# A change to a kernel

A Trainium2 kernel in raw Bass. Each change is traced through the code before it is run; then its result is given, and at the end why.

## The inputs

From the reference program:

~~~python
kernel_name = 'mk_gnn_preln_d4_gnn_r32_d9e126'
~~~

The reference program's inputs, by name, type and shape:

~~~text
x: float32 [3125, 16]
src: int32 [100000]
dst: int32 [100000]
edge_attr_16: float32 [100000, 16]
edge_type_8: int32 [100000]
edge_weight: float32 [100000]
L0_gnn_edge_emb: float32 [8, 256]
L0_gnn_w_ih: float32 [48, 16]
L0_gnn_w_hh: float32 [48, 16]
L0_gnn_b_ih: float32 [48]
L0_gnn_b_hh: float32 [48]
L1_gnn_W_msg: float32 [16, 256]
L1_gnn_b_msg: float32 [256]
L1_gnn_W_attn: float32 [16, 256]
L1_gnn_b_attn: float32 [256]
L2_gnn_w0: float32 [16, 128]
L2_gnn_b0: float32 [128]
L2_gnn_w1: float32 [128, 128]
L2_gnn_b1: float32 [128]
L2_gnn_w2: float32 [128, 128]
L2_gnn_b2: float32 [128]
L2_gnn_w3: float32 [128, 16]
L2_gnn_b3: float32 [16]
L3_gnn_W1: float32 [64, 32]
L3_gnn_b1: float32 [64]
L3_gnn_W2: float32 [16, 64]
L3_gnn_b2: float32 [16]
~~~

## The kernel

This version passes the check below. Parts that the changes do not touch are left out, as marked.

~~~python
from contextlib import ExitStack
import concourse.bass as bass
from concourse import mybir
ALU = mybir.AluOpType
ACT = mybir.ActivationFunctionType
AX = mybir.AxisListType
F32 = mybir.dt.float32
I32 = mybir.dt.int32
BF16 = mybir.dt.bfloat16
FP16 = mybir.dt.float16
P = 128
N, E, D = 3125, 100000, 16
NB = -(-N // P)
NP = NB * P
# ... lines 15 to 17 left out
SC = EC // NS
TB = 8
NT = -(-2 * ((E + NB * (2 * P - 1)) // (2 * P)) // (2 * TB)) * 2 * TB
# ... lines 21 to 28 left out
KP = len(PARTS) * K17
BT = 8
NT2 = -(-(E // P + NB * NB) // (2 * BT)) * 2 * BT
SLOTS2 = NT2 * P
WIDTH_SLOTS = 32
# ... lines 34 to 39 left out
    def sb(name, shape, dt=F32):
        return ctx.enter_context(nc.sbuf_tensor(f"{stage}_{name}", shape, dt))
    def ps(name, shape, dt=F32):
        return ctx.enter_context(nc.psum_tensor(f"{stage}_{name}", shape, dt))
    def sem(name):
        made = nc.alloc_semaphore(f"{stage}_{name}")
        ctx.callback(PAST.append, made)
        return made
# ... lines 48 to 54 left out
def record_keys(nc, a, m):
    with ExitStack() as ctx:
        sb, ps, sem = makers(nc, ctx, "rec")
# ... lines 58 to 73 left out
        def _(sp):
# ... lines 75 to 88 left out
            sp.dma_start(whole, hole[:, None, :].to_broadcast([P, NT // 32, 32 * REC])).then_inc(holes_s, 16)
            sp.dma_start(m.slots2[0:SLOTS2, :].rearrange("(p c n) k -> p c (n k)", p=P, n=64),
                         hole2[:, :, :].rearrange("p n k -> p (n k)")[:, None, :].to_broadcast([P, NT2 // 64, 128])).then_inc(holes_s, 16)
# ... lines 92 to 103 left out
        def _(dve):
# ... lines 105 to 118 left out
            nc.vector.tensor_single_scalar(tmp2_i[:, :], dst_i[:, :], P - 1, ALU.bitwise_and).then_inc(mid, 1)
# ... lines 120 to 128 left out
            nc.vector.tensor_single_scalar(tmp2_i[:, :], src_i[:, :], P - 1, ALU.bitwise_and).then_inc(mid, 1)
# ... lines 130 to 134 left out
            nc.vector.scalar_tensor_tensor(edges[:, :, FIELDS + TIX], src_i[:, :], 8.0, typ_i[:, :], ALU.mult, ALU.add).then_inc(rec, 1)
# ... lines 136 to 154 left out
        def _(act):
            for c in range(4):
                act.wait_ge(feat_in, 16 * (c + 1))
                nc.scalar.copy(edges[:, c * SC:(c + 1) * SC, 0:D],
                               feat[:, :].rearrange("p (c d) -> p c d", d=D)).then_inc(feat_free, 1)
def histogram(nc, m):
    with ExitStack() as ctx:
        sb, ps, sem = makers(nc, ctx, "hist")
        hot_lo, hot_slo = sb("hot_lo", [EP, 2, NS, P], BF16), sb("hot_slo", [EP, 2, NS, P], BF16)
        hot_hi, hot_shi = sb("hot_hi", [EP, 2, NS, NB], BF16), sb("hot_shi", [EP, 2, NS, NB], BF16)
        by_dst, by_src, small = ps("by_dst", [NB, NS * P]), ps("by_src", [NB, P]), ps("small", [P, 512])
# ... lines 166 to 172 stand in the diff
        used_d = [sem("used_d0"), sem("used_d1")]
        used_s = [sem("used_s0"), sem("used_s1")]
        counted, step, mm, root_s = sem("counted"), sem("step"), sem("mm"), sem("root_s")
        block = ctx.enter_context(nc.Block())
        def column(t, s):
            return t[:, :].rearrange("p (j s) -> p j s", j=NS)[:, :, bass.ds(s, 1)]
        def one_hots(eng, lo, hi, lo_f, hi_f, s, h):
            eng.tensor_tensor(lo[:, h], column(lo_f, s).to_broadcast([EP, NS, P]),
                              m.iota_row[0:EP, None, :].to_broadcast([EP, NS, P]), ALU.is_equal)
            return eng.tensor_tensor(hi[:, h], column(hi_f, s).to_broadcast([EP, NS, NB]),
                                     m.iota_row[0:EP, None, 0:NB].to_broadcast([EP, NS, NB]), ALU.is_equal)
        @block.vector
        def _(dve):
# ... lines 186 to 197 left out
            nc.vector.tensor_tensor_scan(incl[:, :], one[:, :], tot[:, :], 0.0, ALU.mult, ALU.add).then_inc(step, 1)
            nc.vector.tensor_tensor(deg[:, :], tot[:, :], by_src[:, :], ALU.add).then_inc(step, 1)
# ... lines 200 to 204 left out
            nc.vector.tensor_scalar(tiles[:, :], tiles_i[:, 1:2], 2.0, None, ALU.mult).then_inc(step, 1)
# ... lines 206 to 210 left out
            nc.vector.scalar_tensor_tensor(m.first[:, 0, :], start[:, 0:1].to_broadcast([NB, P]), float(P), incl[:, :],
                                           ALU.mult, ALU.add).then_inc(step, 1)
# ... lines 213 to 215 left out
            nc.vector.tensor_scalar(past[:, :], m.iota_tiles[0:NB, :], start[:, 1:2], None, ALU.is_ge).then_inc(step, 1)
            dve.wait_ge(step, 16)
            nc.vector.scalar_tensor_tensor(m.blk_hot[:, :], m.iota_tiles[0:NB, :], start[:, 0:1], past[:, :], ALU.is_ge,
                                           ALU.subtract)
            dve.wait_ge(mm, 2)
            h = NT // 2
            nc.vector.tensor_scalar(blk_f[:, :].rearrange("o (a t) -> o a t", a=2), blk_ps[:, :, 0:h], float(NB - 1), None,
# ... lines 223 to 229 stand in the diff
        @block.scalar
        def _(act):
            act.wait_ge(step, 19)
            nc.scalar.activation(m.dis[:, :], root[:, :], ACT.Sqrt).then_inc(root_s, 1)
        @block.tensor
        def _(pe):
            for ap in (by_dst[:, :], by_src[:, :]):
                nc.tensor.matmul(ap, m.zero_row[0:1, 0:NB], m.zero_row[0:1, 0:ap.shape[1]], start=True, stop=True,
                                 skip_group_check=True)
            for h in range(2):
                pe.sem_inc(used_d[h], 1)
                pe.sem_inc(used_s[h], 1)
            with pe.Fori(0, SC // 2) as i:
                for h in range(2):
                    pe.wait_ge(hot_d[h], i + 1)
                    for j in range(NS):
                        last = nc.tensor.matmul(by_dst[:, j * P:(j + 1) * P], hot_hi[:, h, j, :], hot_lo[:, h, j, :],
                                                start=False, stop=True, skip_group_check=True)
                    last.then_inc(used_d[h], 1)
                    pe.wait_ge(hot_s[h], i + 1)
                    for j in range(NS):
                        last = nc.tensor.matmul(by_src[:, :], hot_shi[:, h, j, :], hot_slo[:, h, j, :],
                                                start=False, stop=True, skip_group_check=True)
# ... lines 253 to 256 left out
            pe.sem_inc(counted, 1)
            pe.wait_ge(step, 8)
            nc.tensor.matmul(small[0:NB, 0:1], m.above[0:NB, 0:NB], tiles[:, :], start=True, stop=True)
            nc.tensor.matmul(small[:, 64:64 + NB], deg[:, :], m.ident[0:NB, 0:NB], start=True, stop=True).then_inc(mm, 1)
# ... lines 261 to 265 left out
def rank_and_scatter(nc, m):
    with ExitStack() as ctx:
        sb, ps, sem = makers(nc, ctx, "rank")
        pair = lambda n: [sem(n + "0"), sem(n + "1")]
# ... lines 270 to 285 left out
        turns = SC // 2
# ... lines 287 to 290 left out
        def _(sp):
            with sp.Fori(0, turns) as i:
                for h in range(2):
                    sp.wait_ge(row_used[h], i + 1)
                    sp.dma_start(key_row[:, h], key_rows[bass.ds(2 * i + h, 1)].to_broadcast([EP, NS, EP])).then_inc(row_in[h], 16)
                    sp.dma_start(hi_row[:, h], hi_rows[bass.ds(2 * i + h, 1)].to_broadcast([NB, NS, EP])).then_inc(row_in[h], 16)
        @block.vector
        def _(dve):
            for h in range(2):
                dve.sem_inc(row_used[h], 1)
# ... lines 301 to 310 left out
            def place(i, h):
# ... lines 312 to 318 left out
                nc.vector.tensor_tensor(picked[:, :, :], found[h][:, :, :], hot_lo[:, h], ALU.mult).then_inc(chain, 1)
# ... lines 320 to 326 left out
                nc.vector.tensor_single_scalar(pos[:, 2, :], pos[:, 0, :], P - 1, ALU.bitwise_and).then_inc(chain, 1)
# ... lines 328 to 340 left out
        def _(act):
            act.wait_ge(seeded, 1)
            with act.Fori(0, turns) as i:
                for h in range(2):
                    s = 2 * i + h
                    act.wait_ge(counted[1 - h], i + 1 + h)
                    nc.scalar.copy(next_sb[:, h], next_ps[:, :]).then_inc(state[h], 1)
                    act.wait_ge(sent[h], i * 64 + 16)
                    nc.scalar.copy(staged[:, h], edges[:, :, bass.ds(s, 1), :].rearrange("p j o k -> p j (o k)")).then_inc(rec_in[h], 1)
        @block.tensor
        def _(pe):
            nc.tensor.matmul(next_ps[:, :], m.ident[0:NB, 0:NB], m.first[:, :, :].rearrange("p j l -> p (j l)"),
                             start=True, stop=True, skip_group_check=True).then_inc(seeded, 1)
# ... lines 354 to 384 left out
        sb, ps, sem = makers(nc, ctx, "wts")
        zeroed, loaded, marks, step, all_in, spread = sem("zeroed"), sem("loaded"), sem("marks"), sem("step"), sem("all_in"), sem("spread")
# ... lines 387 to 451 left out
def unpack(nc, m):
    with ExitStack() as ctx:
        sb, ps, sem = makers(nc, ctx, "un")
# ... lines 455 to 458 left out
        kept, step, part_s, turned_s, out_s = sem("kept"), sem("step"), sem("part_s"), sem("turned_s"), sem("out_s")
# ... lines 460 to 464 left out
        def _(sp):
            def turn(q, h):
# ... lines 467 to 472 left out
        def _(dve):
            nc.vector.tensor_copy(m.ident_bf[:, :], m.ident[:, :]).then_inc(step, 1)
            def turn(q, h):
# ... lines 476 to 490 left out
        def _(pe):
            pe.wait_ge(step, 1)
            def turn(q, h):
# ... lines 494 to 501 left out
        def _(act):
            def turn(q, h):
# ... lines 504 to 517 left out
        sb, ps, sem = makers(nc, ctx, "seg")
# ... lines 519 to 523 left out
        near, flags, saved, reread, back_s, step = sem("near"), sem("flags"), sem("saved"), sem("reread"), sem("back_s"), sem("step")
# ... lines 525 to 574 left out
def bucket_order(nc, m):
    part = NT // 8
    turns, wide = NT // 32, 32 * NB
    with ExitStack() as ctx:
        sb, ps, sem = makers(nc, ctx, "bo")
        src_i, hi_i, lo_i = (sb(n, [P, NT], I32) for n in ("src_i", "hi_i", "lo_i"))
        real, hi, hot = sb("real", [P, NT]), sb("hi", [P, NT]), sb("hot", [P, NT, NB], BF16)
# ... lines 582 to 589 left out
        rec_s, row_s, kept = sem("rec_s"), sem("row_s"), sem("kept")
# ... lines 591 to 663 left out
        def _(pe):
# ... lines 665 to 679 left out
            for c in range(8):
                for d in range(c + 1):
                    mask = later if d == c else ones
                    nc.tensor.matmul(base_ps[:, c * NB:(c + 1) * NB], mask[0:part, 0:part], cnt[:, d, :], start=d == 0, stop=False,
                                     skip_group_check=True)
                if c == 0:
# ... lines 686 to 688 left out
                    nc.tensor.matmul(small[:, 3 * NB:4 * NB], ones_f[:, :], tiles[:, :], start=True, stop=True,
                                     skip_group_check=True).then_inc(sums_s, 1)
# ... lines 691 to 721 left out
def bucket_table(nc, m):
    with ExitStack() as ctx:
        sb, ps, sem = makers(nc, ctx, "bt")
        iota, past = sb("iota", [NB, NT2]), sb("past", [NB, 2, NT2], BF16)
        mark, mark_bf, row = sb("mark", [NB, 1]), sb("mark_bf", [NB, 1], BF16), sb("row", [1, NB * NB])
# ... lines 727 to 729 left out
        iota_s, mark_s, past_s, used, step, saved, row_in, ended = map(sem, names)
# ... lines 731 to 778 left out
def adjacency(nc, m):
    total = NT2 // BT
    with ExitStack() as ctx:
        sb, ps, sem = makers(nc, ctx, "adj")
        rec, fld = sb("rec", [P, NT2, 2]), sb("fld", [P, 5, NT2])
        part, rest = sb("part", [P, NT2], BF16), sb("rest", [P, NT2])
        iota16, zeros = sb("iota16", [P, P], FP16), sb("zeros", [P, 512])
        now = sb("now", [P, 2, 5, BT])
        hot, heavy = sb("hot", [P, 2, BT, P], BF16), sb("heavy", [P, 2, BT, 3, P], BF16)
        whole = sb("whole", [P, GROUPS, 512])
        sums = ps("sums", [P, 8 * 512])
        names = ("rec_in", "step", "now_s", "hot_s", "done", "evac", "copied", "cleared")
        rec_in, step, now_s, hot_s, done, evac, copied, cleared = map(sem, names)
# ... lines 792 to 807 left out
        def _(dve):
# ... lines 809 to 825 left out
            def turn(q, h):
                n = 2 * q + h
                wait(dve, done, (n - 1) * BT)
                nc.vector.tensor_copy(now[:, h, :, :], fld[:, :, bass.ds(n * BT, BT)]).then_inc(now_s, 1)
# ... lines 830 to 839 left out
        def _(act):
            act.wait_ge(cleared, 1)
            def strip(s):
                _, until = nc.values_load_multi_w_load_instructions(m.marks[0:1, bass.ds(s, 1), :].rearrange("o s k -> o (s k)"),
                                                                    engines=[mybir.EngineType.Activation], min_val=0, max_val=NT2)
                for k in range(GROUPS):
# ... lines 846 to 848 left out
                    nc.scalar.copy(whole[:, k, :], sums[:, k * 512:(k + 1) * 512]).then_inc(copied, 1)
                    act.wait_ge(copied, GROUPS * s + k + 1)
                    nc.scalar.copy(sums[:, k * 512:(k + 1) * 512], zeros[:, :]).then_inc(evac, 1 if k < GROUPS - 1 else 2)
# ... lines 852 to 855 left out
        def _(pe):
            clear(nc, m, sums[:, :]).then_inc(evac, 8)
            def turn(q, h):
                n = 2 * q + h
                _, at = nc.values_load_multi_w_load_instructions(
                    m.table[0:1, bass.ds(n * BT, BT), :].rearrange("o t k -> o (t k)"), engines=[mybir.EngineType.PE], min_val=0,
                    max_val=(WIDTH_SLOTS - 1) * P)
# ... lines 863 to 875 left out
def normalise(nc, m, stage):
    with ExitStack() as ctx:
        sb, ps, sem = makers(nc, ctx, stage)
        mean, var, sq, eps = sb("mean", [P, NB]), sb("var", [P, NB]), sb("sq", [P, NB, D]), sb("eps", [P, 1])
        step, var_s, root_s = sem("step"), sem("var_s"), sem("root_s")
# ... lines 881 to 883 left out
        def _(dve):
# ... lines 885 to 887 left out
            nc.vector.tensor_scalar(mean[:, :], mean[:, :], 1.0 / D, None, ALU.mult).then_inc(step, 1)
            dve.wait_ge(step, 2)
            nc.vector.tensor_tensor(m.h[:, :, :], m.x[:, :, :], mean[:, :, None].to_broadcast(wide), ALU.subtract).then_inc(step, 1)
            dve.wait_ge(step, 3)
            nc.vector.tensor_tensor(sq[:, :, :], m.h[:, :, :], m.h[:, :, :], ALU.mult).then_inc(step, 1)
# ... lines 893 to 897 left out
            nc.vector.tensor_tensor(m.h[:, :, :], m.h[:, :, :], var[:, :, None].to_broadcast(wide), ALU.mult).then_inc(step, 1)
# ... lines 899 to 904 left out
def type_table(nc, m):
    with ExitStack() as ctx:
        sb, ps, sem = makers(nc, ctx, "typ")
# ... lines 908 to 916 left out
        def _(act):
            act.wait_ge(one, 1)
            act.wait_ge(turned_s, 1)
            nc.scalar.copy(m.ht[0:D, :], turned[:, :]).then_inc(rows_s, 1)
# ... lines 921 to 923 left out
    with ExitStack() as ctx:
        sb, ps, sem = makers(nc, ctx, "tab")
# ... lines 926 to 929 left out
        def _(pe):
            for b in range(NB):
                last = nc.tensor.matmul(table[:, b * P:(b + 1) * P], m.ht[0:D, b * P:(b + 1) * P], m.emb[:, :], start=True,
                                        stop=True, skip_group_check=True)
            last.then_inc(made, 1)
        @block.scalar
        def _(act):
            act.wait_ge(made, 1)
            nc.scalar.copy(prod[:, :], table[:, :]).then_inc(out_s, 1)
# ... lines 939 to 942 left out
                         prod[:, :].rearrange("q (b c) -> q b c", b=NB)).then_inc(saved, 16)
            sp.wait_ge(saved, 16)
def slot_field(m, t0, n, k):
    return m.fields[:, bass.ds(t0, n), k]
# ... lines 947 to 954 stand in the diff
        w = min(512, cols - c)
        last = nc.tensor.matmul(ap[:, c:c + w], m.zero_row[0:1, 0:rows], m.zero_row[0:1, 0:w], start=True, stop=True,
                                skip_group_check=True)
    return last
def aggregate_typed(nc, m):
    with ExitStack() as ctx:
        sb, ps, sem = makers(nc, ctx, "at")
        pair = lambda n: [sem(n + "0"), sem(n + "1")]
        idx, hot = sb("idx", [P, 2, TB], I32), sb("hot", [P, 2, TB, P])
        ring, extra = sb("ring", [P, 2, TB, D]), sb("extra", [P, 2, TB, 2])
        sums = ps("sums", [P, 512])
        idx_s, hot_s, used = pair("idx_s"), pair("hot_s"), pair("used")
        gathered = [pair("gathered0"), pair("gathered1")]
# ... lines 968 to 970 left out
        def _(dve):
            with dve.Fori(0, IT) as i:
                for h in range(2):
                    t0 = (2 * i + h) * TB
                    dve.wait_ge(used[h], i + 1)
                    nc.vector.tensor_copy(idx[:, h, :], slot_field(m, t0, TB, TIX)).then_inc(idx_s[h], 1)
                    nc.vector.tensor_copy(extra[:, h, :, 0], slot_field(m, t0, TB, WGT))
                    nc.vector.tensor_tensor(hot[:, h], slot_field(m, t0, TB, LO)[:, :, None].to_broadcast([P, TB, P]),
                                            m.iota_row[:, None, :].to_broadcast([P, TB, P]), ALU.is_equal).then_inc(hot_s[h], 1)
            for h in range(2):
                dve.wait_ge(used[h], IT + 1)
            nc.vector.tensor_copy(m.sums[:, :, :], sums[:, 0:NB * 20].rearrange("q (b c) -> q b c", b=NB)).then_inc(done, 1)
        @block.gpsimd
        def _(pool):
            with pool.Fori(0, IT) as i:
                for h in range(2):
                    pool.wait_ge(idx_s[h], i + 1)
                    pool.sem_inc(m.pool_passed, 1)
                    for j in range(TB):
                        pool.indirect_dma_start(ring[:, h, j, :], None, m.typed,
                                                bass.IndirectOffsetOnAxis(ap=idx[:, h, j:j + 1], axis=0)
                                                ).then_inc(gathered[h][j // (TB // 2)], 16)
        @block.tensor
        def _(pe):
            clear(nc, m, sums[:, :])
            for h in range(2):
                pe.sem_inc(used[h], 1)
            with pe.Fori(0, IT) as i:
                for h in range(2):
                    t0 = (2 * i + h) * TB
                    pe.wait_ge(hot_s[h], i + 1)
# ... lines 1002 to 1008 stand in the diff
                                                stop=True, skip_group_check=True)
                    last.then_inc(used[h], 1)
def gru(nc, m):
    with ExitStack() as ctx:
        sb, ps, sem = makers(nc, ctx, "gru")
# ... lines 1014 to 1018 left out
        def _(pe):
            for b in range(NB):
                last = nc.tensor.transpose(turned[:, b * P:(b + 1) * P], m.sums[:, b, 0:D], m.ident[:, :])
# ... lines 1022 to 1028 left out
    with ExitStack() as ctx:
        sb, ps, sem = makers(nc, ctx, "gat")
# ... lines 1031 to 1033 left out
        made, act_s, step = sem("made"), sem("act_s"), sem("step")
# ... lines 1035 to 1052 left out
        def _(dve):
            dve.wait_ge(act_s, 1)
            nc.vector.tensor_tensor(hn[:, :, :], rz[:, :, 0:D], gv[:, :, 3 * D:4 * D], ALU.mult).then_inc(step, 1)
# ... lines 1056 to 1060 left out
            nc.vector.tensor_scalar(safe[:, :], m.sums[:, :, D], 2.0, None, ALU.add).then_inc(step, 1)
# ... lines 1062 to 1064 left out
            nc.vector.scalar_tensor_tensor(safe[:, :], safe[:, :], -1.0, pos[:, :], ALU.add, ALU.mult).then_inc(step, 1)
            dve.wait_ge(step, 7)
            nc.vector.tensor_scalar(safe[:, :], safe[:, :], 1.0, None, ALU.add).then_inc(step, 1)
            nc.vector.tensor_tensor(tmp[:, :, :], tmp[:, :, :], rz[:, :, D:2 * D], ALU.mult).then_inc(step, 1)
# ... lines 1069 to 1073 left out
            nc.vector.tensor_tensor(m.dinv[:, :], safe[:, :], pos[:, :], ALU.mult).then_inc(step, 1)
def mt_block(t, b):
    return t[:, b * P:(b + 1) * P]
HB = 4
# ... lines 1078 to 1090 left out
def wait(eng, sem, value):
    if not isinstance(value, int) or value > 0:
        eng.wait_ge(sem, value)
# ... lines 1094 to 1096 left out
def gather(nc, m, pool, table, idx, ring, idx_s, gathered, tiles, turns):
    with pool.Fori(0, turns) as i:
        for h in range(2):
            pool.wait_ge(idx_s, 2 * i + h + 1)
            pool.sem_inc(m.pool_passed, 1)
            for j in range(tiles):
                part = gathered[h][j * len(gathered[h]) // tiles]
                pool.indirect_dma_start(ring[:, h, j, :], None, table,
                                        bass.IndirectOffsetOnAxis(ap=idx[:, h, j:j + 1], axis=0)).then_inc(part, 16)
def attention_rows(nc, m):
    with ExitStack() as ctx:
        sb, ps, sem = makers(nc, ctx, "ar")
        row, rest = sb("row", [P, NB, W40]), sb("rest", [P, NB, D])
        step, saved = sem("step"), sem("saved")
# ... lines 1111 to 1117 left out
        def _(sp):
            sp.wait_ge(step, 4)
            sp.dma_start(m.node40.rearrange("(b q) d -> q b d", q=P), row[:, :, :]).then_inc(saved, 16)
# ... lines 1121 to 1129 left out
def segment_max(nc, m):
    with ExitStack() as ctx:
        sb, ps, sem = makers(nc, ctx, "mx")
        idx, ring = sb("idx", [P, 2, HB], I32), sb("ring", [P, 2, HB, W40])
        src_t, src_w = sb("src_t", [3 * D, 2, 512], BF16), sb("src_w", [P, 2, 512])
        feat, far, hot = sb("feat", [KP, 2, 512], BF16), sb("far", [P, 2, 512]), sb("hot", [P, 2, HB, P])
# ... lines 1136 to 1139 left out
        names = ("idx_s", "src_s", "src_t_s", "wide_s", "src_w_s", "net_s", "logit_s", "run_s", "back_s", "run_e_s", "hot_s",
                 "best_s", "kept", "cleared", "held")
        (idx_s, src_s, src_t_s, wide_s, src_w_s, net_s, logit_s, run_s, back_s, run_e_s, hot_s, best_s, kept, cleared,
         held) = map(sem, names)
# ... lines 1144 to 1146 left out
        def _(sp):
            far_rows = m.far_row.rearrange("(c n) -> c n", n=512)
            feats = m.feat_t.rearrange("k (c n) -> k c n", n=512)
            def load(q, h):
                n = 2 * q + h
                wait(sp, run_s, n - 1)
                sp.dma_start(far[:, h], far_rows[bass.ds(n, 1)].to_broadcast([P, 512])).then_inc(loaded[h], 16)
                sp.dma_start(feat[:, h], feats[:, bass.ds(n, 1), :].rearrange("k o n -> k (o n)")).then_inc(loaded[h], 16)
            batches(sp, HT, 3, 1, load)
        @block.gpsimd
        def _(pool):
            gather(nc, m, pool, m.node40, idx, ring, idx_s, gathered, HB, HT // 2)
        @block.vector
        def _(dve):
            def indices(n, h):
                nc.vector.tensor_copy(idx[:, h, :], slot_field(m, n * HB, HB, SRC)).then_inc(idx_s, 1)
# ... lines 1163 to 1169 stand in the diff
            def turn(q, h):
                n = 2 * q + h
                if inside(n + 2):
                    dve.wait_ge(held, n + 1)
# ... lines 1174 to 1177 left out
                nc.vector.tensor_tensor(logit[:, :, :], net[:, :, :], src_w[:, :, :], ALU.mult).then_inc(logit_s, 1)
# ... lines 1179 to 1184 left out
                one_hot(nc, m, LOE, n, hot[:, h]).then_inc(hot_s, 1)
                if inside(n - 1):
                    keep(n - 1)
            nc.vector.memset(m.top[:, :, :], 0.0).then_inc(cleared, 1)
            dve.wait_ge(cleared, 1)
# ... lines 1190 to 1194 left out
        def _(act):
            def sources(q, h):
                n = 2 * q + h
                act.wait_ge(src_s, n + 1)
                nc.scalar.copy(src_t[:, h], src_ps[:, :]).then_inc(src_t_s, 1)
                nc.scalar.copy(m.held[:, bass.ds(n * HB, HB), :], ring[:, h, :, 0:D]).then_inc(held, 1)
            def widened(n):
                act.wait_ge(wide_s, n + 1)
                wait(act, logit_s, n)
                nc.scalar.copy(src_w[:, :, :], wide[:, :, :]).then_inc(src_w_s, 1)
            def turn(q, h):
# ... lines 1206 to 1209 left out
                for k in range(2):
                    act.wait_ge(back_s, 2 * n + k + 1)
                    nc.scalar.copy(run_e[:, h, 2 * k:2 * k + 2, :], back[k][:, :, :]).then_inc(run_e_s, 1)
# ... lines 1213 to 1216 left out
        def _(pe):
            def sources(q, h):
                n = 2 * q + h
                pe.wait_ge(gathered[h][0], (q + 1) * 16 * HB)
                wait(pe, src_t_s, n)
                pe.sem_inc(m.pe_passed, 1)
# ... lines 1223 to 1237 left out
            def turn(q, h):
# ... lines 1239 to 1251 left out
                wait(pe, kept, 2 * n)
# ... lines 1253 to 1260 left out
            batches(pe, HT, 1, 1, turn)
def split_top(nc, m):
    with ExitStack() as ctx:
        sb, ps, sem = makers(nc, ctx, "spt")
        step = sem("step")
# ... lines 1266 to 1275 left out
def soft_sums(nc, m):
    turns, sets = NT // 2, 3
    with ExitStack() as ctx:
        sb, ps, sem = makers(nc, ctx, "sm")
        feat, low = sb("feat", [KP, 2, 512], BF16), sb("low", [P, 2, 512], FP16)
        hot_t, hot = sb("hot_t", [P, 2, 512], BF16), sb("hot", [P, 2, HB, P])
# ... lines 1282 to 1293 stand in the diff
            low_rows = m.low_row.rearrange("(c n) -> c n", n=512)
            feats = m.feat_t.rearrange("k (c n) -> k c n", n=512)
            for n in range(HT):
                h = n % 2
                if n >= 2:
                    sp.wait_ge(net_s, 2 * n - 2)
                    sp.wait_ge(hot_t_s, n - 1)
                sp.dma_start(low[:, h], low_rows[n:n + 1].to_broadcast([P, 512])).then_inc(loaded[h], 16)
                sp.dma_start(feat[:, h], feats[:, n, :]).then_inc(loaded[h], 16)
                if n == 1:
                    sp.dma_start(rec2[:, :, :], m.rec2_dram).then_inc(order_in, 16)
                    sp.dma_start(row2[:, :], m.row2_dram).then_inc(order_in, 16)
        @block.gpsimd
        def _(pool):
            pool.wait_ge(order_in, 32)
            for t in range(NT):
                pool.indirect_dma_start(m.slots2, bass.IndirectOffsetOnAxis(ap=row2[:, t:t + 1], axis=0),
                                        rec2[:, t, :], None).then_inc(ordered, 16)
            pool.wait_ge(ordered, 16 * NT)
# ... lines 1313 to 1315 left out
        def _(dve):
# ... lines 1317 to 1322 left out
            def spread_hot(n):
                if n >= 2:
                    dve.wait_ge(sums_s, 2 * n - 2)
                one_hot(nc, m, LO, n, hot[:, n % 2]).then_inc(hot_s, 1)
            def enter(r):
                k = r % sets
                src = m.held[:, 2 * r:2 * r + 2, :][:, :, :, None].to_broadcast([P, 2, D, D])
                dve.wait_ge(net_s, r + 1)
                nc.vector.tensor_tensor(four(net_a[k][:, :, :]), four(net_a[k][:, :, :]), src, ALU.mult).then_inc(arg_s, 1)
                nc.vector.tensor_tensor(four(net_m[k][:, :, :]), four(net_m[k][:, :, :]), src, ALU.mult).then_inc(mess_s, 1)
            def weigh(r):
# ... lines 1334 to 1350 stand in the diff
            enter(1)
            weigh(0)
            for r in range(turns):
                if r % 2 == 0 and r + 2 < turns:
                    far_hot(r // 2 + 1)
                if r + 2 < turns:
# ... lines 1357 to 1375 stand in the diff
                    pe.wait_ge(loaded[h], (n // 2 + 1) * 32)
                if r >= sets:
                    pe.wait_ge(both_s, r - sets + 1)
                for j in range(2):
                    c = (2 * (r % 2) + j) * P
                    f = feat[:, h, c:c + P]
                    nc.tensor.matmul(net_a[k][:, j, :], f, m.w6[:, 256:512], start=j == 0, stop=False, skip_group_check=True)
                    last = nc.tensor.matmul(net_m[k][:, j, :], f, m.w6[:, 0:256], start=True, stop=True, skip_group_check=True)
                last.then_inc(net_s, 1)
            def top(r):
                n, k, h = r // 2, r % sets, r // 2 % 2
                if r % 8 == 0:
                    values[:] = blocks_of(nc, m, mybir.EngineType.PE, r, 8)
# ... lines 1389 to 1391 left out
                for j in range(2):
                    c = (2 * (r % 2) + j) * P
                    for part in range(3):
                        last = nc.tensor.matmul(net_a[k][:, j, :], hot_t[:, h, c:c + P],
                                                m.top3[:, bass.ds(values[r % 8], 1), part, :].rearrange("q o c -> q (o c)"),
                                                start=False, stop=part == 2, skip_group_check=True)
                last.then_inc(tops_s, 1)
            def spread(r):
# ... lines 1400 to 1412 stand in the diff
            top(0)
            top(1)
            spread(0)
            for r in range(turns):
                if r + 3 < turns:
                    network(r + 3)
                if r + 2 < turns:
                    top(r + 2)
                if r + 1 < turns:
                    spread(r + 1)
def attend(nc, m):
    with ExitStack() as ctx:
        sb, ps, sem = makers(nc, ctx, "att")
        none, total = sb("none", [P, NB, 256]), sb("total", [P, NB, D])
        step = sem("step")
        den, num = m.acc[:, :, 0:256], m.acc[:, :, 256:512]
        block = ctx.enter_context(nc.Block())
        @block.vector
        def _(dve):
# ... lines 1432 to 1437 left out
            nc.vector.tensor_tensor(none[:, :, :], none[:, :, :], num, ALU.mult).then_inc(step, 1)
# ... lines 1439 to 1442 left out
def convolve(nc, m, stage, layer, width):
    with ExitStack() as ctx:
        sb, ps, sem = makers(nc, ctx, stage)
        sums = ps("sums", [width, NP])
# ... lines 1447 to 1453 left out
        def _(dve):
            dve.wait_ge(made, 1)
            nc.vector.tensor_tensor(m.agg[0:width, :], sums[:, :], m.dinv_row[0:width, :], ALU.mult).then_inc(done, 1)
        @block.tensor
        def _(pe):
            for b in range(NB):
                nc.tensor.matmul(sums[:, b * P:(b + 1) * P], m.g[:, b, 0:width], m.twice[:, :], start=b % 4 == 0, stop=False,
                                 skip_group_check=True)
# ... lines 1462 to 1470 left out
            pe.sem_inc(made, 1)
def dense(nc, m, stage, k):
    with ExitStack() as ctx:
        sb, ps, sem = makers(nc, ctx, stage)
# ... lines 1475 to 1487 left out
def project(nc, m, stage, k, width, activate):
    with ExitStack() as ctx:
        sb, ps, sem = makers(nc, ctx, stage)
# ... lines 1491 to 1498 left out
        def _(pe):
            if activate:
                pe.wait_ge(ready, 1)
            for b in range(NB):
                last = nc.tensor.matmul(out[:, b, :], m.hidden[:, b * P:(b + 1) * P], m.conv_w[k][:, :], start=True, stop=True,
                                        skip_group_check=True)
            last.then_inc(made, 1)
        @block.vector
        def _(dve):
            dve.wait_ge(made, 1)
            nc.vector.tensor_tensor(m.g[:, :, 0:width], out[:, :, :], m.dinv[:, :, None].to_broadcast([P, NB, width]),
                                    ALU.mult).then_inc(scaled, 1)
# ... lines 1511 to 1516 left out
        sb, ps, sem = makers(nc, ctx, "clo")
# ... lines 1518 to 1536 left out
        sb, ps, sem = makers(nc, ctx, "nf")
# ... lines 1538 to 1556 left out
        sb, ps, sem = makers(nc, ctx, "shr")
        wide, rest = sb("wide", [P, NB, HW]), sb("rest", [P, NB, HW])
        filled, step, saved = sem("filled"), sem("step"), sem("saved")
# ... lines 1560 to 1573 left out
def sheaf_messages(nc, m):
    total = NT // TB
    with ExitStack() as ctx:
        sb, ps, sem = makers(nc, ctx, "sh")
        idx, ring, low = sb("idx", [P, 2, TB], I32), sb("ring", [P, 2, TB, HW]), sb("low", [P, 2, TB * P], FP16)
        hot, hot_t = sb("hot", [P, 2, TB, P], BF16), sb("hot_t", [P, TB * P], BF16)
# ... lines 1580 to 1584 left out
        v_ps, sums = ps("v_ps", [P, TB, 2 * D]), ps("sums", [P, 512])
# ... lines 1586 to 1588 left out
        (idx_s, hot_t_s, hot_s, xd_s, ends_s, et_s, ends_t_s, hp_s, hid_s, v_s, vec_s, norm_s, root_s, three_s,
         kept_s, used, chain) = map(sem, names)
# ... lines 1591 to 1597 left out
        def _(sp):
            low_rows = m.low_row.rearrange("(c n) -> c n", n=TB * P)
            def load(q, h):
                n = 2 * q + h
                wait(sp, hot_t_s, n - 1)
                sp.dma_start(low[:, h], low_rows[bass.ds(n, 1)].to_broadcast([P, TB * P])).then_inc(loaded[h], 16)
            batches(sp, total, 3, 1, load)
        @block.vector
        def _(dve):
# ... lines 1607 to 1613 left out
            def spread_hots(n, h):
                wait(dve, used, n - 1)
                nc.vector.tensor_tensor(hot[:, h], slot_field(m, n * TB, TB, LO)[:, :, None].to_broadcast([P, TB, P]),
                                        m.iota_row[:, None, :].to_broadcast([P, TB, P]), ALU.is_equal).then_inc(hot_s, 1)
            def gather_ends(q, h):
# ... lines 1619 to 1625 left out
                nc.vector.tensor_tensor(coef[:, h, :], xd[:, :, D], coef[:, h, :], ALU.mult).then_inc(vec_s, 1)
                if inside(n + 2, total):
                    indices(n + 2, h)
            def turn(q, h):
# ... lines 1630 to 1678 left out
            nc.vector.tensor_tensor(m.h[:, :, :], m.h[:, :, :], sums[:, 0:NB * D].rearrange("q (b d) -> q b d", d=D), ALU.add).then_inc(norm_s, 1)
        @block.scalar
        def _(act):
            def network(n):
                act.wait_ge(et_s, n + 1)
                nc.scalar.copy(ends_t[:, :], et_ps[:, :]).then_inc(ends_t_s, 1)
# ... lines 1685 to 1688 left out
            def turn(q, h):
# ... lines 1690 to 1695 left out
                nc.scalar.copy(m.parts[:, bass.ds(n * TB, TB), :], three[:, h, :, 0, :]).then_inc(kept_s, 1)
            network(0)
            batches(act, total, 1, 1, turn)
        @block.tensor
        def _(pe):
            clear(nc, m, sums[:, :])
            def far_ends(q, h):
                n = 2 * q + h
# ... lines 1704 to 1710 stand in the diff
                                                    m.wide3[:, bass.ds(b, 1), part, :].rearrange("q o c -> q (o c)"), start=part == 0,
                                                    stop=part == 2, skip_group_check=True)
                last.then_inc(xd_s, 1)
            def turned_ends(n, h):
                pe.wait_ge(ends_s, n + 1)
                pe.sem_inc(m.pe_passed, 1)
# ... lines 1717 to 1723 left out
            def vectors(n, half):
# ... lines 1725 to 1727 left out
                for j in range(half * TB // 2, (half + 1) * TB // 2):
                    last = nc.tensor.matmul(v_ps[:, j, :], hid[:, j * P:(j + 1) * P], m.mlp2[:, :], start=True, stop=True,
                                            skip_group_check=True)
                last.then_inc(v_s, 1)
            def spread(n, h):
# ... lines 1733 to 1739 stand in the diff
                                                    three[:, h, j, 1, part * D:(part + 1) * D], start=False, stop=True,
                                                    skip_group_check=True)
                last.then_inc(used, 1)
            def turn(q, h):
# ... lines 1744 to 1763 left out
def to_sources(nc, m):
    with ExitStack() as outer:
        _, ps, _ = makers(nc, outer, "src")
        sums = ps("sums", [3 * D, NP])
        with ExitStack() as ctx:
            sb, _, sem = makers(nc, ctx, "srl")
            wide, hot = sb("wide", [P, N], FP16), sb("hot", [P, 2, N], BF16)
# ... lines 1771 to 1778 left out
            def _(dve):
                dve.wait_ge(iota_s, 1)
                def turn(q, h):
                    t = 2 * q + h
                    wait(dve, used, t - 1)
                    nc.vector.tensor_scalar(hot[:, h, :], wide[:, :], slot_field(m, t, 1, SRCC), None, ALU.is_equal).then_inc(hot_s, 1)
                batches(dve, NT, 3, 1, turn)
            @block.scalar
            def _(act):
                def turn(q, h):
                    n = 2 * q + h
                    wait(act, used, (n - 1) * TB)
                    nc.scalar.copy(ring[:, h], m.parts[:, bass.ds(n * TB, TB), :]).then_inc(ring_s, 1)
# ... lines 1792 to 1806 left out
        with ExitStack() as ctx:
# ... lines 1808 to 1813 left out
            def _(act):
                nc.scalar.copy(total[:, :], sums[:, :]).then_inc(copied, 1)
# ... lines 1816 to 1835 left out
        sb, ps, sem = makers(nc, ctx, "fin")
# ... lines 1837 to 1852 left out
def build(nc, a, out):
    PAST.clear()
# ... lines 1855 to 1866 left out
    m.row2_dram = nc.dram_tensor("row2_dram", [P, NT], I32).ap()
    m.dinv_dram = dram("dinv_dram", [NP])
    with ExitStack() as ctx:
        def on(scope):
            return lambda name, shape, dt=F32: scope.enter_context(nc.sbuf_tensor(name, shape, dt))
        sb = on(ctx)
        m.pool_passed, m.pe_passed = ctx.enter_context(nc.semaphore("pool_passed")), ctx.enter_context(nc.semaphore("pe_passed"))
        m.fields = sb("fields", [P, NT, NF])
        m.ident_bf, m.widen, m.w6 = sb("ident_bf", [P, P], BF16), sb("widen", [3 * D, 256], BF16), sb("w6", [KP, 512], BF16)
# ... lines 1876 to 1882 stand in the diff
        m.emb = sb("emb", [D, 8 * D])
        m.gru_i, m.gru_h = sb("gru_i", [D + 1, 4 * D]), sb("gru_h", [D + 1, 4 * D])
        shapes = [(D, P), (P, P), (P, P), (P, D)]
        m.conv_w = [sb(f"conv_w{k}", list(s)) for k, s in enumerate(shapes)]
        m.conv_b = [sb(f"conv_b{k}", [s[1], 1]) for k, s in enumerate(shapes)]
# ... lines 1888 to 1969 left out
~~~

## The check

Each version is built for the chip and then run in the instruction-level simulator with its race detector on. The run must end, and the outputs must be finite and agree with the reference within bounds. A version can fail by a data race, a semaphore race, a deadlock, NaN or inf, wrong values, a read of memory that it has not written, or a refusal by the build. The simulator fills memory that was never written with NaN and refuses most reads of bytes that still belong to an earlier tile. The race detector takes semaphore waits and drains, with what follows from them, as order. Queue order serves between TensorE's matmuls and transposes, except in the row-tile case below; on another engine it does not order a compute instruction's write after an earlier compute instruction's read, whatever the distance. It also counts as data races, when nothing orders them, two engines on one PSUM bank and 32-partition quadrant, reads included; two matmuls from different row tiles of one tiling mode into one bank and quadrant; and two Pool instructions in which different Q7 cores both read or both write the same 16 partitions, the cores being counted from each operand's start partition. A wait on an engine's compute instruction covers its earlier compute instructions. Most reads of SBUF or PSUM bytes last written under another tensor's name are refused, padding included.

## Change 1, to the kernel above

~~~diff
--- before.py
+++ after.py
@@ -166,7 +166,9 @@
         blk_ps = ps("blk_ps", [1, 2, 512])
         cnt, tot, incl, one = sb("cnt", [NB, NS, P]), sb("tot", [NB, P]), sb("incl", [NB, P]), sb("one", [NB, P])
         tiles_i, tiles, start = sb("tiles_i", [NB, 2], I32), sb("tiles", [NB, 1]), sb("start", [NB, 2])
-        deg, past, blk_f = sb("deg", [NB, P]), sb("past", [NB, NT]), sb("blk_f", [1, NT])
+        deg = sb("deg", [NB, P])
+        past, blk_f = sb("past", [NB, NT]), sb("blk_f", [1, NT])
+        turn, turn_i, side_s = sb("turn", [1, 3, NT // 2]), sb("turn_i", [1, NT // 2], I32), sem("side_s")
         root = sb("root", [P, NB])
         hot_d = [sem("hot_d0"), sem("hot_d1")]
         hot_s = [sem("hot_s0"), sem("hot_s1")]
@@ -223,7 +225,20 @@
                                     ALU.min).then_inc(step, 1)
             dve.wait_ge(step, 17)
             nc.vector.tensor_copy(m.pair[:, :], blk_f[:, :].rearrange("o (t a) -> o t a", a=2)[:, :, 0])
-            nc.vector.tensor_copy(m.blk[:, :], blk_f[:, :]).then_inc(step, 1)
+            dve.sem_inc(step, 1)
+            pairs = blk_f[:, :].rearrange("o (t a) -> o t a", a=2)[:, :, 0]
+            nc.vector.memset(turn[:, 0:1, :], 0.0).then_inc(side_s, 1)
+            nc.vector.memset(turn[:, 1:2, :], 1.0).then_inc(side_s, 1)
+            dve.wait_ge(side_s, 2)
+            nc.vector.tensor_tensor(turn[:, 0, 1:NT // 2], pairs[:, 1:NT // 2], pairs[:, 0:NT // 2 - 1], ALU.not_equal).then_inc(side_s, 1)
+            dve.wait_ge(side_s, 3)
+            nc.vector.tensor_tensor_scan(turn[:, 2, :], turn[:, 1, :], turn[:, 0, :], 0.0, ALU.mult, ALU.add).then_inc(side_s, 1)
+            dve.wait_ge(side_s, 4)
+            nc.vector.tensor_copy(turn_i[:, :], turn[:, 2, :]).then_inc(side_s, 1)
+            dve.wait_ge(side_s, 5)
+            nc.vector.tensor_single_scalar(turn_i[:, :], turn_i[:, :], 1, ALU.bitwise_and).then_inc(side_s, 1)
+            dve.wait_ge(side_s, 6)
+            nc.vector.tensor_scalar(m.side[:, :], turn_i[:, :], 512.0, None, ALU.mult).then_inc(side_s, 1)
             nc.vector.tensor_scalar(root[:, :], small[:, 64:64 + NB], 1e-5, None, ALU.max).then_inc(step, 1)
             dve.wait_ge(root_s, 1)
             nc.vector.reciprocal(m.dis[:, :], m.dis[:, :]).then_inc(step, 1)
@@ -947,8 +962,11 @@
 def blocks_of(nc, m, engine, pair, n):
     _, values = nc.values_load_multi_w_load_instructions(m.pair[0:1, pair:pair + n], engines=[engine], min_val=0, max_val=NB - 1)
     return values
+def sides_of(nc, m, engine, pair, n):
+    _, values = nc.values_load_multi_w_load_instructions(m.side[0:1, pair:pair + n], engines=[engine], min_val=0, max_val=512)
+    return values
 def block_of(m, eng, t):
-    return eng.value_load(m.blk[0:1, bass.ds(t, 1)], min_val=0, max_val=NB - 1)
+    return eng.value_load(m.pair[0:1, bass.ds(t, 1)], min_val=0, max_val=NB - 1)
 def clear(nc, m, ap):
     rows, cols = ap.shape
     for c in range(0, cols, 512):
@@ -1002,7 +1020,7 @@
                     for j in range(TB):
                         if j % (TB // 2) == 0:
                             pe.wait_ge(gathered[h][j // (TB // 2)], (i + 1) * 16 * (TB // 2))
-                        b = block_of(m, pe, t0 + j)
+                        b = block_of(m, pe, (2 * i + h) * (TB // 2) + j // 2)
                         nc.tensor.matmul(sums[:, bass.ds(b * 20, D)], hot[:, h, j, :], ring[:, h, j, :], start=False, stop=True,
                                          skip_group_check=True)
                         last = nc.tensor.matmul(sums[:, bass.ds(b * 20 + D, 1)], hot[:, h, j, :], extra[:, h, j, 0:1], start=False,
@@ -1163,7 +1181,7 @@
             def keep(n):
                 dve.wait_ge(best_s, n + 1)
                 for k in range(2):
-                    b = block_of(m, dve, n * HB + 2 * k)
+                    b = block_of(m, dve, 2 * n + k)
                     row = m.top[:, bass.ds(b, 1), :].rearrange("q o c -> q (o c)")
                     wait(dve, kept, 2 * n + k)
                     nc.vector.tensor_tensor(row, row, best[:, k, :], ALU.subtract).then_inc(kept, 1)
@@ -1282,12 +1300,12 @@
         both = sb("both", [P, 2, 2, 2, 256])
         rec2, row2 = sb("rec2", [P, NT, 2]), sb("row2", [P, NT], I32)
         net_a, net_m = ([ps(f"{n}{k}", [P, 2, 256]) for k in range(sets)] for n in ("net_a", "net_m"))
-        sums = [ps(f"sums{k}", [P, 512]) for k in range(2)]
+        sums, zeros = ps("sums", [P, 2 * 512]), sb("zeros", [P, 1])
         loaded = [sem("loaded0"), sem("loaded1")]
         names = ("hot_t_s", "hot_s", "net_s", "arg_s", "mess_s", "tops_s", "exp_s", "both_s", "sums_s", "kept", "cleared",
-                 "ordered", "order_in")
+                 "ordered", "order_in", "emptied", "emptied_0")
         (hot_t_s, hot_s, net_s, arg_s, mess_s, tops_s, exp_s, both_s, sums_s, kept, cleared, ordered,
-         order_in) = map(sem, names)
+         order_in, emptied, emptied_0) = map(sem, names)
         block = ctx.enter_context(nc.Block())
         @block.sync
         def _(sp):
@@ -1334,17 +1352,8 @@
                 dve.wait_ge(exp_s, r + 1)
                 dve.wait_ge(mess_s, r + 1)
                 nc.vector.tensor_tensor(both[:, r % 2, :, 1, :], net_m[r % sets][:, :, :], both[:, r % 2, :, 0, :], ALU.mult).then_inc(both_s, 1)
-            values = []
-            def add(r):
-                if r % 8 == 0:
-                    values[:] = blocks_of(nc, m, mybir.EngineType.DVE, r, 8)
-                row = m.acc[:, bass.ds(values[r % 8], 1), :].rearrange("q o c -> q (o c)")
-                dve.wait_ge(sums_s, r + 1)
-                if r:
-                    dve.wait_ge(kept, r)
-                nc.vector.tensor_tensor(row, row, sums[r % 2][:, :], ALU.add).then_inc(kept, 1)
             nc.vector.memset(m.acc[:, :, :], 0.0).then_inc(cleared, 1)
-            dve.wait_ge(cleared, 1)
+            nc.vector.memset(zeros[:, :], 0.0).then_inc(cleared, 1)
             far_hot(0)
             spread_hot(0)
             enter(0)
@@ -1357,19 +1366,38 @@
                     enter(r + 2)
                 if r + 1 < turns:
                     weigh(r + 1)
-                add(r)
                 if r % 2 == 0 and r + 2 < turns:
                     spread_hot(r // 2 + 1)
         @block.scalar
         def _(act):
-            for r in range(turns):
+            values, sides = [], []
+            def weight(r):
                 act.wait_ge(tops_s, r + 1)
                 if r >= 2:
                     act.wait_ge(sums_s, r - 1)
                 nc.scalar.activation(both[:, r % 2, :, 0, :], net_a[r % sets][:, :, :], ACT.Exp).then_inc(exp_s, 1)
+            def keep(r):
+                if r % 8 == 0:
+                    values[:] = blocks_of(nc, m, mybir.EngineType.Activation, r, 8)
+                    sides[:] = sides_of(nc, m, mybir.EngineType.Activation, r, 8)
+                row = m.acc[:, bass.ds(values[r % 8], 1), :].rearrange("q o c -> q (o c)")
+                if r:
+                    act.wait_ge(emptied, r)
+                    act.wait_ge(kept, r)
+                nc.scalar.copy(sums[:, bass.ds(512 - sides[r % 8], 512)], zeros[:, 0:1].to_broadcast([P, 512])).then_inc(emptied, 1)
+                act.wait_ge(sums_s, r + 1)
+                nc.scalar.copy(row, sums[:, bass.ds(sides[r % 8], 512)]).then_inc(kept, 1)
+            act.wait_ge(cleared, 2)
+            act.wait_ge(emptied_0, 1)
+            weight(0)
+            weight(1)
+            for r in range(turns):
+                keep(r)
+                if r + 2 < turns:
+                    weight(r + 2)
         @block.tensor
         def _(pe):
-            values = []
+            values, sides = [], []
             def network(r):
                 n, k, h = r // 2, r % sets, r // 2 % 2
                 if r % 2 == 0:
@@ -1400,13 +1428,18 @@
                 n, h = r // 2, r // 2 % 2
                 if r % 2 == 0:
                     pe.wait_ge(hot_s, n + 1)
+                if r % 8 == 0:
+                    sides[:] = sides_of(nc, m, mybir.EngineType.PE, r, 8)
                 pe.wait_ge(both_s, r + 1)
-                if r >= 2:
-                    pe.wait_ge(kept, r - 1)
+                if r:
+                    pe.wait_ge(kept, r)
+                    pe.wait_ge(emptied, r)
                 for j in range(2):
-                    last = nc.tensor.matmul(sums[r % 2][:, :], hot[:, h, 2 * (r % 2) + j, :],
-                                            both[:, r % 2, j].rearrange("q a c -> q (a c)"), start=j == 0, stop=j == 1)
+                    last = nc.tensor.matmul(sums[:, bass.ds(sides[r % 8], 512)], hot[:, h, 2 * (r % 2) + j, :],
+                                            both[:, r % 2, j].rearrange("q a c -> q (a c)"), start=False, stop=True,
+                                            skip_group_check=True)
                 last.then_inc(sums_s, 1)
+            clear(nc, m, sums[:, :]).then_inc(emptied_0, 1)
             network(0)
             network(1)
             network(2)
@@ -1704,7 +1737,7 @@
                 pe.wait_ge(hot_t_s, n + 1)
                 wait(pe, vec_s, n)
                 for k in range(TB // 2):
-                    b = block_of(m, pe, n * TB + 2 * k)
+                    b = block_of(m, pe, n * (TB // 2) + k)
                     for j in (2 * k, 2 * k + 1):
                         for part in range(3):
                             last = nc.tensor.matmul(xd[:, j, :], hot_t[:, j * P:(j + 1) * P],
@@ -1733,7 +1766,7 @@
                 pe.wait_ge(hot_s, n + 1)
                 pe.wait_ge(three_s, n + 1)
                 for k in range(TB // 2):
-                    b = block_of(m, pe, n * TB + 2 * k)
+                    b = block_of(m, pe, n * (TB // 2) + k)
                     for j in (2 * k, 2 * k + 1):
                         for part in range(3):
                             last = nc.tensor.matmul(sums[:, bass.ds(b * D, D)], hot[:, h, j, :],
@@ -1876,7 +1909,7 @@
         m.ident, m.below, m.above = (sb(n, [P, P]) for n in ("ident", "below", "above"))
         m.iota_row, m.iota_col = sb("iota_row", [P, P]), sb("iota_col", [P, 1])
         m.zero_row = sb("zero_row", [1, 512])
-        m.blk, m.pair = sb("blk", [1, NT], I32), sb("pair", [1, NT // 2], I32)
+        m.pair, m.side = sb("pair", [1, NT // 2], I32), sb("side", [1, NT // 2], I32)
         m.ends = sb("ends", [NB, NB])
         m.dis, m.dinv = sb("dis", [P, NB]), sb("dinv", [P, NB])
         m.x, m.h = sb("x", [P, NB, D]), sb("h", [P, NB, D])
~~~

### Trace

1. Hunks in order.
 - Histogram buffers: `deg` is split out. New `turn` [1,3,NT//2] fp32, `turn_i` [1,NT//2] int32, semaphore `side_s`.
 - Histogram DVE: the `m.blk` copy becomes `dve.sem_inc(step, 1)`, and a chain on `side_s` ends in `m.side`.
 - Helpers: `sides_of` is new, and `block_of` reads `m.pair`.
 - `aggregate_typed`, `segment_max` and `sheaf_messages` (twice): `block_of` index halved.
 - `soft_sums` buffers: `sums` is one [P,1024] PSUM tensor, plus `zeros` [P,1], `emptied`, `emptied_0`.
 - `soft_sums` DVE: `add` removed, with its waits on `sums_s` and `kept`; `zeros` is memset.
 - `soft_sums` ACT: `weight`, `keep` and two start waits.
 - `soft_sums` PE: `clear`, `sides`, `start=False` sums, new waits on `kept` and `emptied`.
 - `build`: `m.blk` removed, `m.side` added.

2. Sizes. E=100000 and NB=25 give (100000+25*255)//256 = 415, doubled 830, rounded up to 16: NT=832. There are 416 turns, which is 52 groups of 8, so `pair:pair+8` ends at 416 at most. The histogram adds 4992+1664 bytes per partition for its own scope. `m.blk` to `m.side` saves 1664 for all stages. `zeros` is tiny. The full total cannot be formed; the growth is small.

3. Does the replaced step increment let a wait through early? DVE passes `dve.wait_ge(step, 17)`, then `sem_inc` gives 18 and the `root` instruction gives 19. ACT has `act.wait_ge(step, 19)`, which needs both, the second being completion of the write of `root`. The `sem_inc` does not show that the `m.pair` copy has finished, but no printed wait at 18 needs that. `m.pair` is read in later blocks. The question of an early wait on `step` is closed by the wait on 19.

4. The side chain. Two memsets raise `side_s` to 2, then `wait_ge(side_s, 2)`. `not_equal` writes `turn[:, 0, 1:416]` from `blk_f`, which is complete at step 17, and element 0 keeps 0. Wait 3; the scan computes 1*state+change, a running count of block changes, into row 2. Wait 4; copy to int32. Wait 5; the in-place bitwise and is element for element. Wait 6; times 512 into int32 `m.side`. Every same-engine read follows a semaphore, as the Trainium skill's VectorE page demands. The counts are at most 24, exact in fp32. Values are 0 or 512, within `max_val=512`. The scan has the same operand form as the `incl` scan. All operands are SBUF on partition 0.

5. Halved indices: is the block of tile t always `pair[t//2]`? `tiles` is `tiles_i` times 2.0, so each block owns an even number of tiles and a pair never straddles blocks. In `aggregate_typed`, t0+j halves to (2i+h)*4+j//2; the last is (415-... taken per batch of 8) batch 103: 103*4+3=415. In `segment_max`, n*4+2k gives 2n+k; n=207, k=1 gives 415. In `sheaf_messages`, n*8+2k gives 4n+k; n=103, k=3 gives 415. All in bounds and equal to the old value. Other callers, if any, are in lines left out.

6. The accumulation scheme. `side` flips exactly when the pair's block changes. `spread(r)` adds into bank s_r; `keep(r)` first zeroes bank 1-s_r, then copies the running sum of bank s_r over `m.acc`'s row. For blocks a,a,b: r=0, s=0: bank 1 zeroed, row a = t0. r=1: bank 1 zeroed again, row a = t0+t1. r=2, s=512: PE adds into the zeroed bank 1; ACT zeroes bank 0, row b = t2. The last write to a row is the full run. This needs each block's pairs to be contiguous: `blk_f` counts starts passed and is clamped with `ALU.min` to NB-1, so it does not decrease and the tail joins block 24. A block without a pair keeps the memset zero. Values agree.

7. Do the written-bits make `start=False` overwrite or add garbage? `clear(nc, m, sums[:, :])` issues one `start=True` matmul of 512 columns over 128 rows per bank, setting every bit and writing 0. The skill's PSUM page says ACT writes neither set nor clear bits and that a later matmul without first_mm adds where the bit is set. No later `start=True` touches these two banks, because the six `net` tensors of 2 KiB each hold the other six of eight. Adding to ACT's zeros is therefore the sum itself. The fp32 destination obeys the 4-byte write rule.

8. Bank conflicts on `sums`.
 - Start: ACT waits `emptied_0` 1, put on the last clear matmul, so the first zeroing follows both clears. `spread(0)` follows the clears in PE order.
 - r=0: PE writes bank 0 while ACT zeroes bank 1; different banks. ACT's read of bank 0 waits `sums_s` 1.
 - r=1: PE waits `kept` 1 and `emptied` 1, so both ACT accesses of `keep(0)` are complete.
 - Change at r=200: `spread(200)` writes the bank zeroed by `keep(199)`, waits `emptied` 200. `keep(200)` zeroes the old bank after its own `kept` 200, and `sums_s` 200 was already met.
 - r=415: PE waits 415 on both; ACT waits `sums_s` 416.
 The overlap that stays is one bank each, complementary by `512 - sides[r % 8]`. The addresses that run are disjoint 2 KiB banks.

9. ACT same-engine hazards. Zero after zero: `emptied` r. Zero after an earlier read of that bank, and row write after row write: `kept` r. `act.wait_ge(cleared, 2)` covers both memsets, so `zeros` and `m.acc` are written first. `both[:, r%2, :, 0, :]` is rewritten by `weight(r)` after `sums_s` r-1, which is the completion of PE's read at r-2, itself after DVE's `both_s`.

10. What did the removed `add` order for DVE? `weigh(r)` writes `both[..., 1, :]`; its `exp_s` r+1 comes from `weight(r)`, which waited `sums_s` r-1. Covered. `spread_hot(n)` keeps its own `sums_s` 2n-2. The waits of `far_hot` are left out, but `weigh(2n-2)` runs before `far_hot(n)` and implies `tops_s` 2n-1, so `hot_t`'s readers at turns 2n-4 and 2n-3 are done. `enter` still waits `net_s`. DVE touches `m.acc` no more after the memset, so dropping `cleared` 1 there is harmless.

11. Deadlock. `keep(0)` needs `spread(0)`: it needs `both_s` 1, from `weigh(0)`, from `weight(0)`, from `top(0)`; none waits on `keep`. `spread(1)` needs `keep(0)` and `weigh(1)`, the latter on `weight(1)`, issued before `keep(0)`. `weight(2)` needs `sums_s` 1, already met. General r: `keep(r)` waits `spread(r)`, which waits `keep(r-1)` and `weigh(r)`, which waits `weight(r)`, issued after `keep(r-2)`. `network(r+3)` waits `both_s` r+1, reached before. At r=414 and 415 the guards `r + 2 < turns` stop. No cycle.

12. Build legality. ACT reads and writes PSUM with fp32, and a step-0 source is a broadcast read. Loads of eight values on ACT and PE use the same call as `blocks_of`; ACT and PE now hold 16 each, and `strip` and the `table` load already load several on these engines. `512 - value` is a register expression; whether any register limit binds cannot be read off the printed lines. Offsets end at 1024 columns, and each matmul covers exactly one bank.

13. No fault was found on any traced place. The riskiest access is ACT's zeroing of one bank while PE sums into the other; it is closed by `pe.wait_ge(emptied, r)`, `pe.wait_ge(kept, r)` and `act.wait_ge(kept, r)`. What remains is the register pressure and the treatment of register-held bank offsets. The forecast is a pass.

Verdict before the run: it passes the check (chance of passing: 83 in 100).

### Result

The version passed the check. It also gave the right result on a Trainium2 chip.

## Why change 1 passed

A near version failed with a data race:

~~~text
RaceCondition: Single-core race (core 0)
WRITE(sm_sums) without proper synchronization with prior op WRITE(sm_sums) which is Activation instruction #1768, but this WRITE is only synchronized with Activation instructions through #1766.
Prior Instruction I-10752 : ACT TensorCopy out=[dt.float32@sm_sums_set:R[Activation_tmp_10759][[1024, 128], [1, 512]]] in=[dt.float32@sm_zeros_set:[[1, 128], [0, 512]]]  update:S[sm_emptied]++1
Current Instruction I-10776 : ACT TensorCopy out=[dt.float32@sm_sums_set:R[Activation_tmp_10783][[1024, 128], [1, 512]]] in=[dt.float32@sm_zeros_set:[[1, 128], [0, 512]]]  update:S[sm_emptied]++1
~~~

From that version to this one:

~~~diff
--- before.py
+++ after.py
@@ -1382,8 +1382,9 @@
                     sides[:] = sides_of(nc, m, mybir.EngineType.Activation, r, 8)
                 row = m.acc[:, bass.ds(values[r % 8], 1), :].rearrange("q o c -> q (o c)")
+                if r:
+                    act.wait_ge(emptied, r)
+                    act.wait_ge(kept, r)
                 nc.scalar.copy(sums[:, bass.ds(512 - sides[r % 8], 512)], zeros[:, 0:1].to_broadcast([P, 512])).then_inc(emptied, 1)
                 act.wait_ge(sums_s, r + 1)
-                if r:
-                    act.wait_ge(kept, r)
                 nc.scalar.copy(row, sums[:, bass.ds(sides[r % 8], 512)]).then_inc(kept, 1)
             act.wait_ge(cleared, 2)
~~~

The place where it could most easily break is ACT's zeroing of the spare half of `sums`. Within a run of pairs of one block, `sides` does not change, so `keep(r)` and `keep(r-1)` zero the same 512 columns; at a change, `keep(r)` zeroes the half that `keep(r-1)` has just read. `act.wait_ge(emptied, r)` orders the first case, a write after a write, and `act.wait_ge(kept, r)` the second, a write after a read. Since a wait on an engine's compute instruction covers its earlier compute instructions, the `kept` wait in its new place, on a copy issued after the earlier zeroing, covers the first case too, so the `emptied` wait is not the only order for it. The checker does not take ACT's queue order for either.

The near version lacked the `emptied` wait and placed the `kept` wait after the zeroing. Its message names two ACT copies from `sm_zeros_set` into `sm_sums_set`, I-10752 and I-10776, the earlier one raising `sm_emptied`; the later was ordered with Activation instructions only through #1766, while the earlier zeroing is #1768. That is the first case. The second case was also open there; no run shows it alone.

Against PE, `pe.wait_ge(kept, r)` and `pe.wait_ge(emptied, r)` finish both ACT accesses of `keep(r-1)` before `spread(r)`, and the halves used at once are different banks. The sums add correctly because `clear` leaves the written-bits set and ACT's writes do not change them, as the PSUM page states. The ordering rule comes from the check's text and the message.

The trace in hindsight. Step 9 decided it: "Zero after zero: `emptied` r" is exactly the pair that the near version's message names, and step 8 closes the PE side. Step 5 is garbled in its working, though its result is right: "(415-... taken per batch of 8) batch 103: 103*4+3=415" breaks off mid-formula, though 103*4+3 = 415 is right. Step 6's "`blk_f` counts starts passed" is not borne out by the printed lines: the matmul into `blk_ps` is left out, and a count that took in the start of block 0 would give 1, not 0, for the first tile, since only `ALU.min` follows. A count of block ends passed, such as `past` seems to hold, would give 0 there and would need the clamp at the tail. The step's conclusion, that `blk_f` does not decrease, holds for either count. The recounted numbers hold: NT = 832, 416 turns, 52 groups of 8, 4992 and 1664 bytes. Step 2 left the space total open, step 12 the register limits and step 13 the register-held offsets; the pass settles these for build and simulator, and the run on the chip gave the right result. Step 5 rested on left-out lines for other callers of `block_of`, and step 10 for the waits of `far_hot`, inferred through `weigh`.

To carry over. When a change lets ScalarE zero and read alternating PSUM banks at register-held offsets, check each ScalarE write for a wait on that engine's own earlier write and read of the same bank, placed before the write, as well as the waits against TensorE.
